# A change to a kernel

A Trainium2 kernel in raw Bass. Each change is traced through the code before it is run; then its result is given, and at the end why.

## The inputs

From the reference program:

~~~python
kernel_name = 'mk_adaln_ffn_d1_seqx_r2_032373'
_drawn_inputs = setup_inputs
def setup_inputs(seed: int=0):
    np.random.seed(seed)
    _w = jnp.asarray
    def _rec_inputs():
        import jax
        import jax.numpy as jnp
        _rk = jax.random.key(seed)
        x = -0.000125 + 0.9999 * jax.random.normal(jax.random.fold_in(_rk, 1), (2, 2048, 512), jnp.float32)
        _lenS = 2048 - jax.random.randint(jax.random.fold_in(_rk, 7), (2,), 0, max(1, 2048 // 4) + 1, jnp.int32)
        _lenS2 = 2048 - jax.random.randint(jax.random.fold_in(_rk, 8), (2,), 0, max(1, 2048 // 4) + 1, jnp.int32)
        cond_1024 = jax.random.uniform(jax.random.fold_in(_rk, 11), (2, 512), jnp.float32, 0.0, 0.999927)
        return (x, cond_1024)
    x, cond_1024 = _rec_inputs()
    def _L0_cond_setup():
        import jax, jax.numpy as jnp
        import numpy as np
        DT = 0.001
        key = jax.random.key(seed)
        k1, k2 = jax.random.split(key)
        inputs = jax.random.normal(k1, (16, 1024, 512), dtype=jnp.float32)
        initial_state = jax.random.uniform(k2, (16, 512), dtype=jnp.float32)
        return {'inputs': inputs, 'initial_state': initial_state}
    _L0_cond_all = _L0_cond_setup()
    _L0_cond_in = {k: v for k, v in _L0_cond_all.items() if k in ()}
    del _L0_cond_all
    def _L0_ffn_setup():
        import jax, jax.numpy as jnp
        import numpy as np
        B, S, D = (4, 1024, 512)
        N_EXPERTS, EXPERT_SIZE = (16, 128)
        WIDTH = N_EXPERTS * EXPERT_SIZE
        key = jax.random.key(seed)
        k_x, k_w1, k_w2, k_g = jax.random.split(key, 4)
        x = jax.random.normal(k_x, (B, S, D), dtype=jnp.float32)
        w1 = jax.random.normal(k_w1, (D, WIDTH), dtype=jnp.float32) / np.sqrt(D).astype(np.float32)
        b1 = jnp.zeros((WIDTH,), dtype=jnp.float32)
        w2 = jax.random.normal(k_w2, (WIDTH, D), dtype=jnp.float32) / np.sqrt(WIDTH).astype(np.float32)
        b2 = jnp.zeros((D,), dtype=jnp.float32)
        return {'x': x, 'w1': w1, 'b1': b1, 'w2': w2, 'b2': b2}
    _L0_ffn_all = _L0_ffn_setup()
    _L0_ffn_in = {k: v for k, v in _L0_ffn_all.items() if k in ('w1', 'b1', 'w2', 'b2')}
    del _L0_ffn_all
    return {'x': x, 'cond_1024': cond_1024, 'L0_ffn_w1': _L0_ffn_in['w1'], 'L0_ffn_b1': _L0_ffn_in['b1'], 'L0_ffn_w2': _L0_ffn_in['w2'], 'L0_ffn_b2': _L0_ffn_in['b2']}
def setup_inputs(seed=0):
    import zlib
    import numpy as np
    out = dict(_drawn_inputs(seed))
    spreads = {'L0_ffn_b1': (0.0, 0.8), 'L0_ffn_b2': (0.0, 0.8)}
    factors = {}
    for name, (base, spread) in spreads.items():
        noise = np.random.default_rng([zlib.crc32(name.encode()), seed]).standard_normal(out[name].shape)
        drawn = base * np.exp(spread * noise) if base else spread * noise
        out[name] = jnp.asarray(drawn.astype(out[name].dtype))
    for name, factor in factors.items():
        out[name] = (out[name] * factor).astype(out[name].dtype)
    return out
~~~

## The kernel

This version passes the check below. Parts that the changes do not touch are left out, as marked.

~~~python
from contextlib import ExitStack
import numpy as np
import concourse.bass as bass
from concourse import mybir
ALU = mybir.AluOpType
ACT = mybir.ActivationFunctionType
AXIS = mybir.AxisListType
F32 = mybir.dt.float32
BF16 = mybir.dt.bfloat16
I32 = mybir.dt.int32
P = 128
DT = 0.001
PER_DT = float(np.float32(1.0 / float(np.float32(DT))))
def spike_ffn(nc, x, x_turned, cond, cond_cols, w1, w_pairs, b1_cols, b2, out):
    B, S, D = x.shape
    F = w1.shape[1]
    BLK = S // P
    DC = D // P
    FC = F // P
    NE = B * DC
    ROWS = B * S
    XQ = 4
    TQ = BLK // XQ
    XH = 8
    TH = BLK // XH
    WQ = 4
    STRIP = 32
    STRIPS = P // STRIP
# ... lines 29 to 35 stand in the diff
    out_rows = out.rearrange("b s d -> (b s) d")
    x_rows = x.rearrange("b s d -> (b s) d")
    x_sixteen = x_turned.rearrange("b d (k t) -> (b d k) t", t=BLK)
    def piece(q):
        return slice(q * TQ, (q + 1) * TQ)
    with ExitStack() as ctx:
        def sb(name, shape, dt=F32):
            return ctx.enter_context(nc.sbuf_tensor(name, shape, dt))
        def sem(name):
            return ctx.enter_context(nc.semaphore(name))
        def psum(name):
            return ctx.enter_context(nc.psum_tensor(name, [P, 512], F32))
        x_sb = [sb(f"x_sb{b}", [P, BLK, D]) for b in range(B)]
        w_sb = sb("w_sb", [P, FC, 2, D])
        w1_sb = sb("w1_sb", [P, DC, F])
        total_two = [sb(f"total_two{b}", [P, TH, D]) for b in range(B)]
        total = [sb(f"total{b}", [P, D]) for b in range(B)]
        block_sum = sb("block_sum", [P, B, DC, P + 1])
        under = [sb(f"under{b}", [P, DC, P]) for b in range(B)]
        idle_part = sb("idle_part", [P, D])
# ... lines 56 to 67 stand in the diff
        b1_col = sb("b1_col", [P, FC])
        relu_b1 = sb("relu_b1", [P, FC])
        minus_relu_b1 = sb("minus_relu_b1", [P, FC])
        start_c = sb("start_c", [P, NE])
        goal = sb("goal", [P, 2, NE])
        half_ulp = sb("half_ulp", [P, 2, NE])
        start_t = sb("start_t", [P, 2, NE])
        below = sb("below", [P, 2, NE])
        theta_p = sb("theta_p", [P, 2, NE])
        theta_q = sb("theta_q", [P, 2, NE])
        theta_c = sb("theta_c", [P, 2, NE])
        theta = sb("theta", [P, 2, NE])
        theta_sum = sb("theta_sum", [P, 2, NE])
# ... lines 81 to 108 stand in the diff
        from_general = sb("from_general", [P, 1], I32)
        general_x = sb("general_x", [P, D])
        to_general = sb("to_general", [P, 1], I32)
# ... lines 112 to 120 stand in the diff
        table_hidden = w_sb[:, :, 0, :]
        w2_sb = w_sb[:, :, 1, :]
# ... lines 123 to 139 left out
        own_at_i = sb("own_at_i", [P, 1], I32)
        own_token = sb("own_token", [P, 1])
        is_last = sb("is_last", [P, 1])
        ps_turn = psum("ps_turn")
        ps_met = psum("ps_met")
# ... lines 145 to 152 stand in the diff
        x_in = [[sem(f"x_in{b}_{h}") for h in range(XH)] for b in range(B)]
        w_in = [sem(f"w_in{m}") for m in range(FC)]
# ... lines 155 to 159 left out
        const_ready = sem("const_ready")
# ... lines 161 to 174 left out
        sums_ready = sem("sums_ready")
        idle_part_cleared = sem("idle_part_cleared")
        b2_first_in = sem("b2_first_in")
        idle_part_ready = sem("idle_part_ready")
# ... lines 179 to 191 stand in the diff
        odd_ready = sem("odd_ready")
        checks_summed = sem("checks_summed")
        redo_ready = sem("redo_ready")
        strip_first_ready = sem("strip_first_ready")
        strips_summed = sem("strips_summed")
# ... lines 197 to 203 stand in the diff
        hidden_summed = sem("hidden_summed")
        hidden_ready = sem("hidden_ready")
# ... lines 206 to 223 left out
        def over(ap, n):
            return ap.rearrange("p (t o) -> p t o", o=1).to_broadcast([P, ap.shape[1], n])
        def along(ap, m):
            return ap.rearrange("p (o k) -> p o k", o=1).to_broadcast([P, m, ap.shape[1]])
        def own(b):
            return slice(b * DC, (b + 1) * DC)
# ... lines 230 to 233 left out
        def _(sp):
# ... lines 235 to 262 left out
            sp.dma_start(b2_row[:, :], b2.rearrange("(o d) -> o d", o=1).to_broadcast([P, D])).then_inc(b2_in, 16)
            for i in range(WQ):
                part = slice(i * (F // WQ), (i + 1) * (F // WQ))
                sp.dma_start(w1_sb[:, :, part], w1.rearrange("(c p) f -> p c f", p=P)[:, :, part]).then_inc(w1_in[i], 16)
# ... lines 267 to 273 stand in the diff
            sp.wait_ge(singles_scattered, 16 * NE)
            sp.wait_ge(general_scattered, 16)
        @block.gpsimd
        def _(pool):
            steps = [0]
            def chain(ins):
                steps[0] += 1
                ins.then_inc(pool_step, 1)
                pool.wait_ge(pool_step, steps[0])
# ... lines 283 to 301 stand in the diff
                for c in range(DC):
                    col = b * DC + c
                    pool.indirect_dma_start(out=rates[:, col, :], out_offset=None, in_=x_sixteen,
                                            in_offset=bass.IndirectOffsetOnAxis(ap=sixteen_at[:, col:col + 1], axis=0)
# ... lines 306 to 310 left out
            def add_idle(b, begin, end):
                for t in range(begin, end):
                    last = pool.tensor_tensor(x_sb[b][:, t, :], x_sb[b][:, t, :], idle_row[:, :], ALU.add)
# ... lines 314 to 324 stand in the diff
            for b in range(B):
                if b == 1:
                    pool.wait_ge(general_listed, 1)
                    pool.indirect_dma_start(out=general_x[:, :], out_offset=None, in_=x_rows,
                                            in_offset=bass.IndirectOffsetOnAxis(ap=from_general[:, :], axis=0)
                                            ).then_inc(general_got, 16)
                pool.wait_ge(idle_stored[b], 16 * XQ)
                for c in range(DC):
                    col = b * DC + c
# ... lines 334 to 341 left out
            with pool.If(redo > 1):
                pool.wait_ge(singles_scattered, 16 * NE)
                pool.wait_ge(general_scattered, 16)
                pool.dma_start(own_init, cond.rearrange("(o b) d -> o b d", o=1).to_broadcast([P, B, D])).then_inc(
                    again_init_in, 16)
                for b in range(B):
                    with pool.Fori(1, redo) as tile:
                        pool.wait_ge(again_at_ready, tile + b * BLK)
                        pool.sem_inc(passed, 1)
# ... lines 351 to 353 left out
                        pool.wait_ge(again_row_ready, tile + b * BLK)
                        pool.sem_inc(passed, 1)
# ... lines 356 to 359 left out
                        pool.wait_ge(again_scattered, tile * 16 + b * BLK * 16)
                        pool.sem_inc(passed, 1)
                    pool.sem_inc(passed, 1)
                pool.sem_inc(passed, 1)
        @block.scalar
        def _(act):
            steps = [0]
            def chain(ins):
                steps[0] += 1
                ins.then_inc(act_step, 1)
                act.wait_ge(act_step, steps[0])
            act.dma_start(b1_col[:, :], b1_cols).then_inc(b1_in, 16)
            def table_chunk(m, part):
                act.wait_ge(w_in[m], 16)
# ... lines 374 to 379 stand in the diff
                               ACT.Copy).then_inc(sums_ready, 1)
# ... lines 381 to 385 left out
            for c in range(1, DC):
                table_chunk(0, slice(c * P, (c + 1) * P))
            for half in range(2):
                table_chunk(1, slice(half * 2 * P, (half + 1) * 2 * P))
            for m in range(2, FC):
                table_chunk(m, slice(0, D))
                if m == 6:
# ... lines 393 to 402 stand in the diff
                               bias=b1_col[:, m:m + 1], scale=PER_DT).then_inc(ready, 1)
            for m in range(FC):
                relu_hidden(m, hidden_summed, m + 1, hidden_ready)
                if 1 <= m <= DC:
                    act.activation(table_row[m - 1], ps_table[m - 1][:, :], ACT.Copy).then_inc(table_rows_ready, 1)
            act.wait_ge(redo_ready, 1)
            redo = redo_count(act)
            with act.If(redo > 1):
                for b in range(B):
                    with act.Fori(1, redo) as tile:
                        act.wait_ge(again_spk_turned, tile + b * BLK)
                        act.activation(spk_t[:, :, :], ps_small[:, :].rearrange("p (c k) -> p c k", c=DC),
                                       ACT.Copy).then_inc(again_spk_copied, 1)
# ... lines 416 to 418 left out
                    act.sem_inc(passed, 1)
                act.sem_inc(passed, 1)
            act.sem_inc(passed, 1)
        @block.vector
        def _(dve):
            steps = [0]
            def chain(ins):
                steps[0] += 1
                ins.then_inc(dve_step, 1)
                dve.wait_ge(dve_step, steps[0])
            dve.memset(idle_part[:, :], 0.0).then_inc(idle_part_cleared, 1)
            chain(dve.memset(token_keep[:, :], 1.0))
            dve.memset(token_keep[:, :].rearrange("p (g k) -> p g k", k=BLK)[:, :, 0:1], 0.0)
# ... lines 432 to 437 stand in the diff
                dve.tensor_scalar(minus_relu_b1[:, :], b1_col[:, :], -1.0, 0.0, ALU.mult, ALU.min).then_inc(b1_ready, 1)
                dve.wait_ge(w_in[0], 16)
                weights = table_hidden[:, 0, 0:P]
                chain(dve.tensor_scalar(weights, weights, PER_DT, b1_col[:, 0:1], ALU.mult, ALU.add))
# ... lines 442 to 455 left out
            def rise_levels():
                dve.wait_ge(start_in, 16)
                chain(dve.tensor_copy(start_t[:, :, :], along(start_c[:, :], 2)))
                chain(dve.tensor_tensor(below[:, :, :], start_t[:, :, :], goal[:, :, :], ALU.subtract))
                chain(dve.tensor_tensor(below[:, :, :], below[:, :, :], half_ulp[:, :, :], ALU.add))
                dve.tensor_scalar(theta_p[:, :, :], below[:, :, :], -(1.0 - 2.0 ** -24), None, ALU.mult)
                chain(dve.tensor_scalar(theta_q[:, :, :], below[:, :, :], -1.0, None, ALU.mult))
                chain(dve.scalar_tensor_tensor(out=theta[:, :, :], in0=theta_q[:, :, :], scalar=2.0 ** -24 * (1 + 2.0 ** -10),
                                               in1=theta_q[:, :, :], op0=ALU.mult, op1=ALU.add))
                for guess in (theta_q, theta_p):
                    chain(dve.tensor_tensor(theta_c[:, :, :], guess[:, :, :], start_t[:, :, :], ALU.add))
# ... lines 467 to 476 stand in the diff
            def block_totals(b, begin, end):
# ... lines 478 to 488 left out
            def find_blocks(b):
                mine = own(b)
                dve.wait_ge(totals_summed, b + 1)
                chain(dve.tensor_tensor(under[b][:, :, :], ps_turn[:, :].rearrange("p (c k) -> p c k", c=DC),
                                        over(theta_sum[:, 0, mine], P), ALU.is_lt))
                dve.sem_inc(blocks_compared, 1)
# ... lines 495 to 511 stand in the diff
                dve.wait_ge(sixteen_got[b], 16 * DC)
                chain(dve.tensor_scalar(flat, flat, 0.0, DT, ALU.max, ALU.mult))
# ... lines 514 to 567 stand in the diff
                chain(dve.tensor_scalar(under_zero[:, :], start_c[:, :], 0.0, None, ALU.is_lt))
# ... lines 569 to 585 stand in the diff
                chain(dve.tensor_tensor(redo_f[:, :], ps_checks[:, 1:2], crowd[:, :], ALU.add))
                chain(dve.tensor_scalar(redo_f[:, :], redo_f[:, :], 0.5, float(BLK), ALU.is_gt, ALU.mult))
                dve.tensor_scalar(redo_i[:, :], redo_f[:, :], 1.0, None, ALU.add).then_inc(redo_ready, 1)
            def add_idle(b, begin, end):
                dve.wait_ge(idle_copied, 1)
                tokens = x_sb[b][:, begin:end, :]
                last = dve.tensor_tensor(tokens, tokens, along(ps_idle[:, :], end - begin), ALU.add)
                if end % TQ == 0:
                    last.then_inc(idle_added[b][end // TQ - 1], 1)
# ... lines 595 to 605 left out
            block_totals(0, 6, XH)
# ... lines 607 to 644 stand in the diff
            chain(dve.tensor_tensor(general_x[:, :], general_x[:, :], b2_row[:, :], ALU.add))
# ... lines 646 to 655 left out
            def again_spikes(b, tile):
                dve.sem_inc(again_at_ready, 1)
                dve.wait_ge(again_got, tile * 16 + b * BLK * 16)
# ... lines 659 to 668 left out
                dve.sem_inc(again_spk_ready, 1)
# ... lines 670 to 672 left out
                dve.wait_ge(again_out_summed, tile + b * BLK)
                loop_chain(dve.tensor_tensor(own_row, ps_out[:, :], b2_row[:, :], ALU.add))
                loop_chain(dve.tensor_tensor(own_row, own_row, own_x, ALU.add))
                dve.sem_inc(again_row_ready, 1)
                dve.wait_ge(again_scattered, tile * 16 + b * BLK * 16)
# ... lines 678 to 683 left out
            with dve.If(redo > 1):
                dve.wait_ge(again_init_in, 16)
                for b in range(B):
# ... lines 687 to 700 left out
                    dve.sem_inc(passed, 1)
                dve.sem_inc(passed, 1)
            dve.sem_inc(passed, 1)
        @block.tensor
        def _(pe):
# ... lines 706 to 709 left out
            def table_part(m, begin, end):
                if m == 0 and end == 1:
                    pe.wait_ge(first_columns_ready, 1)
                else:
                    pe.wait_ge(table_hidden_ready, parts_ready(m, end))
                if m == 0:
                    pe.wait_ge(w2_first_in, 16)
                for c in range(begin, end):
                    last = pe.matmul(ps_table[c][:, :], table_hidden[:, m, c * P:(c + 1) * P], w2_sb[:, m, :],
                                     start=(m == 0), stop=(m == FC - 1))
                if end == DC:
                    last.then_inc(table_summed, 1)
            def table_chunk(m):
                table_part(m, 0, DC)
# ... lines 724 to 736 left out
            def join_strips():
                pe.wait_ge(strips_copied, 1)
                pe.wait_ge(strip_first_ready, 1)
                pe.matmul(ps_idle[:, :], strip_first[:, 0:1].to_broadcast([P, P]), idle_base[:, :],
                          start=True, stop=True).then_inc(idle_summed, 1)
            def sum_totals(b):
                pe.wait_ge(totals_ready, b + 1)
                if b > 0:
                    pe.wait_ge(sums_ready, b)
                else:
                    pe.wait_ge(const_ready, 4)
                for c in range(DC):
# ... lines 749 to 785 stand in the diff
                        pe.wait_ge(ready, base + m - 1)
                    for c in range(DC):
                        last = pe.matmul(ps_hidden[m % 2][:, 0:P], w1_sb[:, c, m * P:(m + 1) * P],
                                         spk_t[:, c, :], start=(c == 0), stop=(c == DC - 1))
                    yield last
            def second_layer(ready, base):
                for m in range(FC):
                    pe.wait_ge(ready, base + m + 1)
                    last = pe.matmul(ps_out[:, :], hidden[m], w2_sb[:, m, :], start=(m == 0), stop=(m == FC - 1))
# ... lines 795 to 800 left out
            table_part(1, 0, 2)
            table_part(1, 2, DC)
            for m in range(2, 6):
                table_chunk(m)
            sum_totals(0)
            for m in range(6, 9):
                table_chunk(m)
            table_chunk(9)
# ... lines 809 to 832 stand in the diff
            for last in first_layer(hidden_ready, 0):
                last.then_inc(hidden_summed, 1)
            sum_checks()
            second_layer(hidden_ready, 0).then_inc(out_summed, 1)
            pe.wait_ge(redo_ready, 1)
            redo = redo_count(pe)
            with pe.If(redo > 1):
                pe.wait_ge(row_ready, 1)
                for b in range(B):
                    for c in range(DC):
                        pe.transpose(ps_turn[:, c * P:(c + 1) * P], block_sum[:, b, c, 0:P], ident[:, :])
                    for c in range(DC):
                        last = pe.transpose(ps_met[:, c * P:(c + 1) * P], block_sum[:, b, c, 1:P + 1], ident[:, :])
                    last.then_inc(again_turned, 1)
                    with pe.Fori(1, redo) as tile:
                        pe.wait_ge(again_spk_ready, tile + b * BLK)
                        for c in range(DC):
                            last = pe.transpose(ps_small[:, c * P:(c + 1) * P], own_spk[:, c * P:(c + 1) * P], ident[:, :])
                        last.then_inc(again_spk_turned, 1)
                        pe.wait_ge(again_spk_copied, tile + b * BLK)
                        base = tile * FC + (b * BLK * FC - FC)
                        for last in first_layer(again_hidden_ready, base):
                            last.then_inc(again_hidden_summed, 1)
                        second_layer(again_hidden_ready, base).then_inc(again_out_summed, 1)
                    pe.sem_inc(passed, 1)
                pe.sem_inc(passed, 1)
            pe.sem_inc(passed, 1)
def kernel(**inputs):
# ... lines 861 to 865 left out
    B, S, D = x.shape
# ... lines 867 to 885 left out
~~~

## The check

Each version is built for the chip and then run in the instruction-level simulator with its race detector on. The run must end, and the outputs must be finite and agree with the reference within bounds. A version can fail by a data race, a semaphore race, a deadlock, NaN or inf, wrong values, a read of memory that it has not written, or a refusal by the build. The simulator fills memory that was never written with NaN and refuses most reads of bytes that still belong to an earlier tile. The race detector takes semaphore waits and drains, with what follows from them, as order. Queue order serves between TensorE's matmuls and transposes, except in the row-tile case below; on another engine it does not order a compute instruction's write after an earlier compute instruction's read, whatever the distance. It also counts as data races, when nothing orders them, two engines on one PSUM bank and 32-partition quadrant, reads included; two matmuls from different row tiles of one tiling mode into one bank and quadrant; and two Pool instructions in which different Q7 cores both read or both write the same 16 partitions, the cores being counted from each operand's start partition. A wait on an engine's compute instruction covers its earlier compute instructions. Most reads of SBUF or PSUM bytes last written under another tensor's name are refused, padding included.

## Change 1, to the kernel above

~~~diff
--- before.py
+++ after.py
@@ -29,7 +29,7 @@
     BY_HAND = 9
     WARM = 8
     FAR = 4.0 * ROWS
-    NOT_FIRST = 1024.0
+    NEVER = 1.0e30
     assert BLK == 16 and D == 512 and B == 2 and F == 2048
     x_blk = x.rearrange("b (p t) d -> b p t d", t=BLK)
     out_blk = out.rearrange("b (p t) d -> b p t d", t=BLK)
@@ -56,12 +56,20 @@
         idle_base = sb("idle_base", [P, D])
         idle_row = sb("idle_row", [P, D])
         b2_row = sb("b2_row", [P, D])
-        weigh = sb("weigh", [P, 7 * P], BF16)
-        same = sb("same", [P, D], BF16)
-        hot = sb("hot", [P, NE, P])
+        block_hot = [sb(f"block_hot{b}", [P, DC, P], BF16) for b in range(B)]
+        block_hot_t = [sb(f"block_hot_t{b}", [P, DC, P], BF16) for b in range(B)]
+        token_under = sb("token_under", [P, NE, BLK + 1], BF16)
+        token_hot = sb("token_hot", [P, NE, BLK], BF16)
+        many = [sb(f"many{b}", [P, BLK]) for b in range(B)]
+        many_run = [sb(f"many_run{b}", [P, BLK], BF16) for b in range(B)]
+        grid = [sb(f"grid{b}", [P, 2 * BLK], BF16) for b in range(B)]
+        member = [sb(f"member{b}", [P, DC, P], BF16) for b in range(B)]
+        facts = sb("facts", [P, NE, 3], BF16)
         spk_t = sb("spk_t", [P, DC, P])
         ident = sb("ident", [P, P])
-        upper = sb("upper", [P, P])
+        ident_b = sb("ident_b", [P, P], BF16)
+        ones_b = sb("ones_b", [P, P], BF16)
+        upper_b = sb("upper_b", [P, P], BF16)
         up_to = sb("up_to", [P, P])
         ones = sb("ones", [P, P])
         token_keep = sb("token_keep", [P, DC * BLK], BF16)
@@ -81,28 +89,24 @@
         part_i = sb("part_i", [P, 1], I32)
         strip_i = sb("strip_i", [P, 1], I32)
         strip_first = sb("strip_first", [P, 1])
-        slot_i = sb("slot_i", [P, P], I32)
-        slot_name = sb("slot_name", [P, P])
+        name_i = sb("name_i", [P, P + 1], I32)
+        name_f = sb("name_f", [P, P + 1])
+        block_name = name_f[:, 0:P]
+        slot_name = name_f[:, 1:P + 1]
         sixteen_i = sb("sixteen_i", [P, NE], I32)
         sixteen_f = sb("sixteen_f", [P, NE])
         blocks_under = sb("blocks_under", [P, NE])
         sum_at = sb("sum_at", [P, NE])
         sixteen_at = sb("sixteen_at", [P, NE], I32)
-        some = sb("some", [P, NE])
-        valid = sb("valid", [P, NE])
-        far = sb("far", [P, NE])
-        token_base = sb("token_base", [P, NE])
+        batch_row = sb("batch_row", [P, NE])
         rates = sb("rates", [P, NE, BLK])
         climb = sb("climb", [P, NE, BLK])
-        under_16 = sb("under_16", [P, NE, BLK])
         tokens_under = sb("tokens_under", [P, NE])
-        token = sb("token", [P, NE])
+        slot_part = sb("slot_part", [P, DC, BLK])
+        count_part = sb("count_part", [P, NE, BLK])
         met = sb("met", [P, NE])
-        is_first = sb("is_first", [P, NE])
-        leads = sb("leads", [P, NE])
-        single = sb("single", [P, NE])
-        leads_run = sb("leads_run", [P, NE])
         slot = sb("slot", [P, NE])
+        row_at = sb("row_at", [P, NE])
         not_single = sb("not_single", [P, NE])
         to_single = sb("to_single", [P, NE], I32)
         none_far = sb("none_far", [P, 1])
@@ -112,9 +116,9 @@
         over_two = sb("over_two", [P, NE])
         under_zero = sb("under_zero", [P, NE])
         checks = sb("checks", [P, 2])
+        slot_count = sb("slot_count", [P, 1])
+        slot_place = sb("slot_place", [P, 2])
         slot_row = sb("slot_row", [P, 1])
-        slot_rows = sb("slot_rows", [P, B])
-        diagonal = sb("diagonal", [P, P])
         crowd = sb("crowd", [P, 1])
         redo_f = sb("redo_f", [P, 1])
         redo_i = sb("redo_i", [P, 1], I32)
@@ -145,8 +149,10 @@
         ps_small = psum("ps_small")
         ps_idle = psum("ps_idle")
         ps_table = [psum(f"ps_table{c}") for c in range(DC)]
-        ps_spread = [ps_met, ps_turn]
-        ps_slots = ps_met
+        ps_counts = [ps_met[:, b * BLK:(b + 1) * BLK] for b in range(B)]
+        ps_before = [ps_met[:, 2 * BLK + b:2 * BLK + b + 1] for b in range(B)]
+        ps_back = ps_met[:, 4 * BLK:4 * BLK + NE * 2 * BLK].rearrange("p (e k) -> p e k", e=NE)
+        ps_rows = ps_met[:, 4 * BLK + NE * 2 * BLK:4 * BLK + NE * 2 * BLK + 3]
         ps_hidden = [ps_turn, ps_small]
         ps_out = ps_table[0]
         ps_checks = ps_table[DC - 1]
@@ -179,13 +185,16 @@
         sixteen_listed = sem("sixteen_listed")
         sixteen_got = [sem(f"sixteen_got{b}") for b in range(B)]
         token_ready = sem("token_ready")
-        token_spread = sem("token_spread")
-        met_counted = sem("met_counted")
-        leads_ready = sem("leads_ready")
-        leads_before = sem("leads_before")
-        slot_ready = sem("slot_ready")
-        hot_ready = sem("hot_ready")
-        slots_found = sem("slots_found")
+        blocks_picked = sem("blocks_picked")
+        blocks_turned = sem("blocks_turned")
+        blocks_copied = sem("blocks_copied")
+        tokens_counted = sem("tokens_counted")
+        general_run = sem("general_run")
+        general_before = sem("general_before")
+        general_numbered = sem("general_numbered")
+        given_back = sem("given_back")
+        members_ready = sem("members_ready")
+        rows_summed = sem("rows_summed")
         singles_listed = sem("singles_listed")
         general_listed = sem("general_listed")
         general_got = sem("general_got")
@@ -197,7 +206,7 @@
         strips_copied = sem("strips_copied")
         idle_summed = sem("idle_summed")
         idle_copied = sem("idle_copied")
-        reading_psum = sem("reading_psum")
+        adding = sem("adding")
         idle_added = [[sem(f"idle_added{b}_{q}") for q in range(XQ)] for b in range(B)]
         idle_stored = [sem(f"idle_stored{b}") for b in range(B)]
         spk_ready = sem("spk_ready")
@@ -267,7 +276,7 @@
             def store_idle(b, q):
                 sp.wait_ge(idle_added[b][q], 1)
                 sp.dma_start(out_blk[b, :, piece(q), :], x_sb[b][:, piece(q), :]).then_inc(idle_stored[b], 16)
-            for b, q in ((0, 0), (0, 3), (0, 1), (0, 2), (1, 3), (1, 0), (1, 1), (1, 2)):
+            for b, q in ((0, 0), (0, 1), (0, 2), (0, 3), (1, 3), (1, 0), (1, 2), (1, 1)):
                 store_idle(b, q)
             for b in range(B):
                 sp.wait_ge(idle_stored[b], 16 * XQ)
@@ -283,19 +292,20 @@
             chain(pool.memset(ones[:, :], 1.0))
             pool.sem_inc(ones_ready, 1)
             chain(pool.memset(ident[:, :], 0.0))
-            chain(pool.memset(weigh[:, :], NOT_FIRST))
+            chain(pool.memset(ident_b[:, :], 0.0))
+            chain(pool.memset(ones_b[:, :], 1.0))
             pool.iota(part_i[:, :], pattern=[[1, 1]], base=0, channel_multiplier=1).then_inc(const_ready, 1)
-            pool.iota(slot_i[:, :], pattern=[[1, P]], base=1, channel_multiplier=0).then_inc(const_ready, 1)
+            pool.iota(name_i[:, :], pattern=[[1, P + 1]], base=0, channel_multiplier=0).then_inc(const_ready, 1)
             pool.iota(sixteen_i[:, :], pattern=[[P * P, NE]], base=0, channel_multiplier=P).then_inc(const_ready, 1)
             pool.affine_select(out=up_to[:, :], in_=ones[:, :], compare_op=ALU.is_ge, fill=0.0, base=0,
                                pattern=[[1, P]], channel_multiplier=-1).then_inc(const_ready, 1)
             pool.wait_ge(first_columns_ready, 1)
             pool.affine_select(out=ident[:, :], in_=ident[:, :], compare_op=ALU.not_equal, fill=1.0, base=0,
                                pattern=[[-1, P]], channel_multiplier=1).then_inc(const_ready, 1)
-            pool.affine_select(out=upper[:, :], in_=ones[:, :], compare_op=ALU.is_gt, fill=0.0, base=0,
+            pool.affine_select(out=ident_b[:, :], in_=ident_b[:, :], compare_op=ALU.not_equal, fill=1.0, base=0,
+                               pattern=[[-1, P]], channel_multiplier=1).then_inc(const_ready, 1)
+            pool.affine_select(out=upper_b[:, :], in_=ones_b[:, :], compare_op=ALU.is_gt, fill=0.0, base=0,
                                pattern=[[1, P]], channel_multiplier=-1).then_inc(const_ready, 1)
-            pool.affine_select(out=weigh[:, :], in_=weigh[:, :], compare_op=ALU.is_gt, fill=1.0, base=3 * P,
-                               pattern=[[-1, 7 * P]], channel_multiplier=1).then_inc(const_ready, 1)
             last_row = pool.to_reg(ROWS - 1)
             for b in range(B):
                 pool.wait_ge(sixteen_listed, b + 1)
@@ -314,11 +324,7 @@
                     if t % TQ == TQ - 1:
                         last.then_inc(idle_added[b][t // TQ], 1)
             pool.wait_ge(idle_copied, 1)
-            pool.wait_ge(reading_psum, 1)
-            add_idle(0, 12, 14)
-            pool.wait_ge(reading_psum, 2)
-            add_idle(0, 14, 16)
-            pool.wait_ge(reading_psum, 3)
+            pool.wait_ge(adding, 1)
             add_idle(1, 12, 16)
             add_idle(1, 8, 12)
             pool.wait_ge(singles_listed, 1)
@@ -374,6 +380,10 @@
                 weights = table_hidden[:, m, part]
                 chain(act.activation(weights, weights, ACT.Relu, bias=b1_col[:, m:m + 1], scale=PER_DT))
                 act.activation(weights, weights, ACT.Identity, bias=minus_relu_b1[:, m:m + 1]).then_inc(table_hidden_ready, 1)
+            def copy_blocks(b):
+                act.wait_ge(blocks_turned, b + 1)
+                act.activation(block_hot_t[b][:, :, :], ps_small[:, :].rearrange("p (c k) -> p c k", c=DC),
+                               ACT.Copy).then_inc(blocks_copied, 1)
             def copy_sums(b):
                 act.wait_ge(blocks_compared, b + 1)
                 act.activation(block_sum[:, b, :, 1:P + 1], ps_turn[:, :].rearrange("p (c k) -> p c k", c=DC),
@@ -393,10 +403,13 @@
                     copy_sums(0)
                 if m == 11:
                     copy_sums(1)
+                if m == 14:
+                    copy_blocks(0)
             act.wait_ge(strips_summed, 1)
             act.activation(idle_base[:, :], ps_idle[:, :], ACT.Copy).then_inc(strips_copied, 1)
             act.wait_ge(idle_summed, 1)
             act.activation(idle_row[:, :], ps_idle[:, :], ACT.Copy).then_inc(idle_copied, 1)
+            copy_blocks(1)
             def relu_hidden(m, summed, count, ready):
                 act.wait_ge(summed, count)
                 act.activation(hidden[m], ps_hidden[m % 2][:, 0:P], ACT.Relu,
@@ -432,6 +445,11 @@
             for n in range(2):
                 dve.memset(goal[:, n, :], n + 1.0)
                 dve.memset(half_ulp[:, n, :], (n + 1.0) * 2.0 ** -25)
+            dve.memset(token_under[:, :, 0:1], 1.0)
+            dve.memset(token_under[:, :, BLK:BLK + 1], 0.0)
+            dve.memset(facts[:, :, 0:1], 1.0)
+            for b in range(B):
+                dve.memset(batch_row[:, own(b)], float(b * S))
             chain(dve.memset(block_sum[:, :, :, 0:1], 0.0))
             def first_columns():
                 dve.wait_ge(b1_in, 16)
@@ -467,10 +485,11 @@
                     chain(dve.tensor_tensor(theta_c[:, :, :], theta_c[:, :, :], goal[:, :, :], ALU.is_ge))
                     chain(dve.copy_predicated(theta[:, :, :], theta_c[:, :, :].bitcast(I32), guess[:, :, :]))
                 chain(dve.tensor_scalar(theta_sum[:, :, :], theta[:, :, :], PER_DT, None, ALU.mult))
-                chain(dve.tensor_scalar(some[:, :], theta[:, 0, :], 0.0, None, ALU.is_gt))
+                chain(dve.tensor_scalar(theta_c[:, 0, :], theta[:, 0, :], 0.0, NEVER, ALU.is_le, ALU.mult))
+                chain(dve.tensor_tensor(theta_sum[:, 0, :], theta_sum[:, 0, :], theta_c[:, 0, :], ALU.add))
             def names():
                 dve.wait_ge(const_ready, 3)
-                chain(dve.tensor_copy(slot_name[:, :], slot_i[:, :]))
+                chain(dve.tensor_copy(name_f[:, :], name_i[:, :]))
                 chain(dve.tensor_copy(sixteen_f[:, :], sixteen_i[:, :]))
                 chain(dve.tensor_scalar(strip_i[:, :], part_i[:, :], STRIP - 1, None, ALU.bitwise_and))
                 dve.tensor_scalar(strip_first[:, :], strip_i[:, :], 0.0, None, ALU.is_equal).then_inc(strip_first_ready, 1)
@@ -495,17 +514,15 @@
                 chain(dve.tensor_reduce(blocks_under[:, mine], under[b][:, :, :], AXIS.X, ALU.add))
                 dve.scalar_tensor_tensor(out=sixteen_at[:, mine], in0=blocks_under[:, mine], scalar=float(P - 1),
                                          in1=sixteen_f[:, mine], op0=ALU.min, op1=ALU.add).then_inc(sixteen_listed, 1)
-            def find_bases(b):
+            def find_sums(b):
                 mine = own(b)
                 dve.wait_ge(sums_ready, b + 1)
-                chain(dve.scalar_tensor_tensor(out=valid[:, mine], in0=blocks_under[:, mine], scalar=P - 0.5,
-                                               in1=some[:, mine], op0=ALU.is_lt, op1=ALU.mult))
                 chain(dve.scalar_tensor_tensor(out=under[b][:, :, :], in0=under[b][:, :, :], scalar=DT,
                                                in1=block_sum[:, b, :, 1:P + 1], op0=ALU.mult, op1=ALU.mult))
-                dve.tensor_scalar(far[:, mine], valid[:, mine], -FAR, FAR + 1.0 + b * S, ALU.mult, ALU.add)
                 chain(dve.tensor_reduce(sum_at[:, mine], under[b][:, :, :], AXIS.X, ALU.max))
-                chain(dve.scalar_tensor_tensor(out=token_base[:, mine], in0=blocks_under[:, mine], scalar=float(BLK),
-                                               in1=far[:, mine], op0=ALU.mult, op1=ALU.add))
+            def pick_blocks(b):
+                dve.tensor_tensor(block_hot[b][:, :, :], over(blocks_under[:, own(b)], P), along(block_name, DC),
+                                  ALU.is_equal).then_inc(blocks_picked, 1)
             def find_tokens(b):
                 mine = own(b)
                 flat = rates[:, mine, :].rearrange("p e t -> p (e t)")
@@ -514,54 +531,53 @@
                 chain(dve.tensor_tensor_scan(climb[:, mine, :].rearrange("p e t -> p (e t)"), token_keep[:, :], flat, 0.0,
                                              ALU.mult, ALU.add))
                 chain(dve.tensor_tensor(climb[:, mine, :], climb[:, mine, :], over(sum_at[:, mine], BLK), ALU.add))
-                chain(dve.tensor_tensor(under_16[:, mine, :], climb[:, mine, :], over(theta[:, 0, mine], BLK), ALU.is_lt))
-                chain(dve.tensor_reduce(tokens_under[:, mine], under_16[:, mine, :], AXIS.X, ALU.add))
-                chain(dve.scalar_tensor_tensor(out=token[:, mine], in0=tokens_under[:, mine], scalar=BLK - 1.0,
-                                               in1=token_base[:, mine], op0=ALU.min, op1=ALU.add))
+                chain(dve.tensor_tensor(token_under[:, mine, 1:BLK], climb[:, mine, 0:BLK - 1],
+                                        over(theta[:, 0, mine], BLK - 1), ALU.is_lt))
+                chain(dve.tensor_tensor(token_hot[:, mine, :], token_under[:, mine, 0:BLK], token_under[:, mine, 1:BLK + 1],
+                                        ALU.subtract))
                 dve.sem_inc(token_ready, 1)
-            def count_met(b):
-                dve.wait_ge(token_spread, b + 1)
-                dve.wait_ge(const_ready, 7)
-                if b == B - 1:
-                    dve.sem_inc(reading_psum, 1)
-                for c in range(DC):
-                    col = b * DC + c
-                    chain(dve.scalar_tensor_tensor(out=same[:, :], in0=ps_spread[b][:, :], scalar=token[:, col:col + 1],
-                                                   in1=weigh[:, (3 - c) * P:(7 - c) * P], op0=ALU.is_equal, op1=ALU.mult,
-                                                   accum_out=met[:, col:col + 1]))
-                dve.sem_inc(met_counted, 1)
-            def find_leads(b):
-                mine = own(b)
-                chain(dve.scalar_tensor_tensor(out=is_first[:, mine], in0=met[:, mine], scalar=NOT_FIRST - 0.5,
-                                               in1=valid[:, mine], op0=ALU.is_lt, op1=ALU.mult))
-                chain(dve.scalar_tensor_tensor(out=leads[:, mine], in0=met[:, mine], scalar=1.5,
-                                               in1=is_first[:, mine], op0=ALU.is_gt, op1=ALU.mult))
-                chain(dve.tensor_tensor_scan(leads_run[:, mine], ones[:, 0:DC], leads[:, mine], 0.0, ALU.mult, ALU.add))
-                dve.sem_inc(leads_ready, 1)
+            def find_general(b):
+                dve.wait_ge(tokens_counted, b + 1)
+                chain(dve.tensor_scalar(many[b][:, :], ps_counts[b], 1.5, None, ALU.is_gt))
+                chain(dve.tensor_tensor_scan(many_run[b][:, :], ones[:, 0:BLK], many[b][:, :], 0.0, ALU.mult, ALU.add))
+                chain(dve.tensor_copy(grid[b][:, BLK:2 * BLK], ps_counts[b]))
+                dve.sem_inc(general_run, 1)
+            def number_general(b):
+                dve.wait_ge(general_before, b + 1)
+                chain(dve.scalar_tensor_tensor(out=grid[b][:, 0:BLK], in0=many_run[b][:, :], scalar=ps_before[b],
+                                               in1=many[b][:, :], op0=ALU.add, op1=ALU.mult))
+                dve.sem_inc(general_numbered, 1)
             def find_slots(b):
                 mine = own(b)
-                dve.wait_ge(leads_before, b + 1)
-                chain(dve.scalar_tensor_tensor(out=slot[:, mine], in0=leads_run[:, mine], scalar=ps_small[:, b:b + 1],
-                                               in1=leads[:, mine], op0=ALU.add, op1=ALU.mult))
-                chain(dve.tensor_tensor(hot[:, mine, :], over(slot[:, mine], P), along(slot_name[:, :], DC), ALU.is_equal))
-                dve.sem_inc(hot_ready, 1)
-            def list_singles():
-                chain(dve.tensor_tensor(single[:, :], is_first[:, :], leads[:, :], ALU.subtract))
-                chain(dve.tensor_scalar(not_single[:, :], single[:, :], -FAR, FAR - 1.0, ALU.mult, ALU.add))
-                dve.tensor_tensor(to_single[:, :], token[:, :], not_single[:, :], ALU.add).then_inc(singles_listed, 1)
+                dve.wait_ge(given_back, b + 1)
+                chain(dve.tensor_tensor(slot_part[:, :, :], ps_back[:, mine, 0:BLK], token_hot[:, mine, :], ALU.mult))
+                chain(dve.tensor_reduce(slot[:, mine], slot_part[:, :, :], AXIS.X, ALU.add))
             def first_spikes():
-                dve.wait_ge(slots_found, 1)
-                chain(dve.tensor_tensor(spk_t[:, :, :], over(token[:, own(0)], P), along(ps_slots[:, 0:P], DC), ALU.is_equal))
+                chain(dve.tensor_tensor(spk_t[:, :, :], over(slot[:, own(0)], P), along(slot_name, DC), ALU.is_equal))
             def second_spikes():
-                dve.wait_ge(slots_found, 2)
                 for c in range(DC):
-                    last = dve.scalar_tensor_tensor(out=spk_t[:, c, :], in0=ps_slots[:, P:2 * P],
-                                                    scalar=token[:, DC + c:DC + c + 1], in1=spk_t[:, c, :],
-                                                    op0=ALU.is_equal, op1=ALU.add)
+                    last = dve.scalar_tensor_tensor(out=spk_t[:, c, :], in0=slot_name, scalar=slot[:, DC + c:DC + c + 1],
+                                                    in1=spk_t[:, c, :], op0=ALU.is_equal, op1=ALU.add)
                     if c < DC - 1:
                         last.then_inc(dve_step, 1)
                 steps[0] += DC - 1
                 last.then_inc(spk_ready, 1)
+            def list_singles():
+                chain(dve.tensor_tensor(count_part[:, :, :], ps_back[:, :, BLK:2 * BLK], token_hot[:, :, :], ALU.mult))
+                chain(dve.tensor_reduce(met[:, :], count_part[:, :, :], AXIS.X, ALU.add))
+                chain(dve.tensor_reduce(tokens_under[:, :], token_under[:, :, 1:BLK], AXIS.X, ALU.add))
+                chain(dve.scalar_tensor_tensor(out=row_at[:, :], in0=blocks_under[:, :], scalar=float(BLK),
+                                               in1=tokens_under[:, :], op0=ALU.mult, op1=ALU.add))
+                chain(dve.tensor_scalar(not_single[:, :], met[:, :], 1.0, FAR, ALU.not_equal, ALU.mult))
+                chain(dve.tensor_tensor(row_at[:, :], row_at[:, :], batch_row[:, :], ALU.add))
+                dve.tensor_tensor(to_single[:, :], row_at[:, :], not_single[:, :], ALU.add).then_inc(singles_listed, 1)
+            def find_members():
+                for b in range(B):
+                    chain(dve.tensor_tensor(member[b][:, :, :], over(slot[:, own(b)], P), along(slot_name, DC), ALU.is_equal))
+                    chain(dve.tensor_scalar(facts[:, own(b), 1:2].rearrange("p e o -> p (e o)"), blocks_under[:, own(b)],
+                                            float(b * P), None, ALU.add))
+                chain(dve.tensor_copy(facts[:, :, 2:3].rearrange("p e o -> p (e o)"), tokens_under[:, :]))
+                dve.sem_inc(members_ready, 1)
             def find_odd():
                 dve.tensor_tensor(over_two[:, :].rearrange("p (b c) -> p b c", b=B), block_sum[:, :, :, P],
                                   theta_sum[:, 1, :].rearrange("p (b c) -> p b c", b=B), ALU.is_ge)
@@ -569,17 +585,18 @@
                 chain(dve.tensor_tensor(over_two[:, :], over_two[:, :], under_zero[:, :], ALU.add))
                 chain(dve.tensor_reduce(checks[:, 1:2], over_two[:, :], AXIS.X, ALU.add))
             def count_crowd():
-                chain(dve.tensor_tensor(checks[:, 0:1], leads_run[:, DC - 1:DC], leads_run[:, NE - 1:NE], ALU.add))
+                chain(dve.tensor_tensor(checks[:, 0:1], many_run[0][:, BLK - 1:BLK], many_run[1][:, BLK - 1:BLK], ALU.add))
                 dve.sem_inc(odd_ready, 1)
             def list_general():
-                for b in range(B):
-                    chain(dve.scalar_tensor_tensor(out=diagonal[:, :], in0=ps_slots[:, b * P:(b + 1) * P], scalar=1.0,
-                                                   in1=ident[:, :], op0=ALU.mult, op1=ALU.mult, accum_out=slot_rows[:, b:b + 1]))
-                chain(dve.tensor_tensor(slot_row[:, :], slot_rows[:, 0:1], slot_rows[:, 1:2], ALU.add))
-                chain(dve.tensor_scalar(none_far[:, :], slot_row[:, :], 0.5, FAR, ALU.is_lt, ALU.mult))
-                dve.tensor_scalar(from_general[:, :], slot_row[:, :], -1.0, 0.0, ALU.add, ALU.max)
-                dve.scalar_tensor_tensor(out=to_general[:, :], in0=slot_row[:, :], scalar=-1.0, in1=none_far[:, :],
-                                         op0=ALU.add, op1=ALU.add).then_inc(general_listed, 1)
+                dve.wait_ge(rows_summed, 1)
+                chain(dve.tensor_scalar(slot_count[:, :], ps_rows[:, 0:1], 1.0, None, ALU.max))
+                chain(dve.reciprocal(slot_count[:, :], slot_count[:, :]))
+                chain(dve.tensor_scalar(slot_place[:, :], ps_rows[:, 1:3], slot_count[:, 0:1], None, ALU.mult))
+                chain(dve.tensor_scalar(none_far[:, :], ps_rows[:, 0:1], 0.5, FAR, ALU.is_lt, ALU.mult))
+                chain(dve.scalar_tensor_tensor(out=slot_row[:, :], in0=slot_place[:, 0:1], scalar=float(BLK),
+                                               in1=slot_place[:, 1:2], op0=ALU.mult, op1=ALU.add))
+                dve.tensor_copy(from_general[:, :], slot_row[:, :])
+                dve.tensor_tensor(to_general[:, :], slot_row[:, :], none_far[:, :], ALU.add).then_inc(general_listed, 1)
             def judge():
                 dve.wait_ge(checks_summed, 1)
                 chain(dve.tensor_scalar(crowd[:, :], ps_checks[:, 0:1], P + 0.5, None, ALU.is_gt))
@@ -607,38 +624,40 @@
             idle_by_hand(5)
             block_totals(1, 0, 1)
             find_blocks(0)
+            pick_blocks(0)
             idle_by_hand(6)
             block_totals(1, 1, 3)
             idle_by_hand(7)
             block_totals(1, 3, 5)
-            find_bases(0)
+            find_sums(0)
             block_totals(1, 5, 6)
             idle_by_hand(8)
             block_totals(1, 6, XH)
             find_blocks(1)
             find_tokens(0)
-            find_bases(1)
-            count_met(0)
-            find_leads(0)
-            dve.wait_ge(idle_copied, 1)
-            dve.sem_inc(reading_psum, 1)
+            pick_blocks(1)
+            find_general(0)
+            find_sums(1)
+            number_general(0)
+            find_slots(0)
+            first_spikes()
+            find_tokens(1)
+            find_general(1)
+            number_general(1)
+            find_slots(1)
+            second_spikes()
+            dve.sem_inc(adding, 1)
             add_idle(0, 0, 4)
-            find_tokens(1)
-            find_slots(0)
-            count_met(1)
-            find_leads(1)
-            first_spikes()
-            find_slots(1)
-            dve.sem_inc(reading_psum, 1)
             add_idle(0, 4, 8)
-            second_spikes()
             add_idle(0, 8, 12)
+            add_idle(0, 12, 16)
+            list_singles()
+            find_members()
             add_idle(1, 0, 4)
-            add_idle(1, 4, 8)
-            list_singles()
-            list_general()
             find_odd()
             count_crowd()
+            list_general()
+            add_idle(1, 4, 8)
             judge()
             dve.wait_ge(general_got, 16)
             dve.wait_ge(b2_in, 16)
@@ -749,37 +768,43 @@
                     last = pe.matmul(ps_turn[:, c * P:(c + 1) * P], total[b][:, c * P:(c + 1) * P], up_to[:, :],
                                      start=True, stop=True)
                 last.then_inc(totals_summed, 1)
-            def spread_tokens(b):
+            def turn_blocks(b):
+                pe.wait_ge(blocks_picked, b + 1)
+                if b == 0:
+                    pe.wait_ge(const_ready, 6)
+                else:
+                    pe.wait_ge(blocks_copied, b)
+                for c in range(DC):
+                    last = pe.matmul(ps_small[:, c * P:(c + 1) * P], block_hot[b][:, c, :], ident_b[:, :], start=True, stop=True)
+                last.then_inc(blocks_turned, 1)
+            def count_tokens(b):
                 pe.wait_ge(token_ready, b + 1)
-                if b == 0:
-                    pe.wait_ge(const_ready, 5)
-                else:
-                    pe.wait_ge(sums_ready, B)
                 for c in range(DC):
-                    col = b * DC + c
-                    last = pe.transpose(ps_spread[b][:, c * P:(c + 1) * P], token[:, col:col + 1].to_broadcast([P, P]), ident[:, :])
-                last.then_inc(token_spread, 1)
-            def count_leads(b):
-                pe.wait_ge(leads_ready, b + 1)
-                pe.wait_ge(const_ready, 6)
-                last = pe.matmul(ps_small[:, b:b + 1], upper[:, :], leads_run[:, (b + 1) * DC - 1:(b + 1) * DC],
-                                 start=True, stop=(b == 0))
+                    last = pe.matmul(ps_counts[b], block_hot[b][:, c, :], token_hot[:, b * DC + c, :],
+                                     start=(c == 0), stop=(c == DC - 1))
+                last.then_inc(tokens_counted, 1)
+            def count_before(b):
+                pe.wait_ge(general_run, b + 1)
+                pe.wait_ge(const_ready, 7)
+                last = pe.matmul(ps_before[b], upper_b[:, :], many_run[b][:, BLK - 1:BLK], start=True, stop=(b == 0))
                 if b > 0:
-                    last = pe.matmul(ps_small[:, b:b + 1], ones[:, :], leads_run[:, DC - 1:DC], start=False, stop=True)
-                last.then_inc(leads_before, 1)
+                    last = pe.matmul(ps_before[b], ones_b[:, :], many_run[0][:, BLK - 1:BLK], start=False, stop=True)
+                last.then_inc(general_before, 1)
+            def give_back(b):
+                pe.wait_ge(general_numbered, b + 1)
+                pe.wait_ge(blocks_copied, b + 1)
+                for c in range(DC):
+                    last = pe.matmul(ps_back[:, b * DC + c, :], block_hot_t[b][:, c, :], grid[b][:, :], start=True, stop=True)
+                last.then_inc(given_back, 1)
+            def sum_rows():
+                pe.wait_ge(members_ready, 1)
+                for e in range(NE):
+                    last = pe.matmul(ps_rows, member[e // DC][:, e % DC, :], facts[:, e, :], start=(e == 0), stop=(e == NE - 1))
+                last.then_inc(rows_summed, 1)
             def sum_checks():
                 pe.wait_ge(odd_ready, 1)
                 pe.wait_ge(table_rows_ready, DC)
                 pe.matmul(ps_checks[:, 0:2], ones[:, :], checks[:, :], start=True, stop=True).then_inc(checks_summed, 1)
-            def find_slots(b):
-                pe.wait_ge(hot_ready, b + 1)
-                if b == 0:
-                    pe.wait_ge(met_counted, 1)
-                for c in range(DC):
-                    col = b * DC + c
-                    last = pe.matmul(ps_slots[:, b * P:(b + 1) * P], token[:, col:col + 1].to_broadcast([P, P]),
-                                     hot[:, col, :], start=(c == 0), stop=(c == DC - 1))
-                last.then_inc(slots_found, 1)
             def first_layer(ready, base):
                 for m in range(FC):
                     if m >= 2:
@@ -809,24 +834,25 @@
             table_part(10, 0, 3)
             sum_totals(1)
             table_part(10, 3, DC)
-            table_chunk(11)
-            spread_tokens(0)
+            table_part(11, 0, 3)
+            turn_blocks(0)
+            table_part(11, 3, DC)
+            count_tokens(0)
             add_strips(0, FC - BY_HAND + 1)
+            count_before(0)
             table_part(12, 0, 1)
             join_strips()
-            table_part(12, 1, 3)
-            count_leads(0)
-            table_part(12, 3, DC)
-            table_part(13, 0, 3)
-            spread_tokens(1)
-            table_part(13, 3, DC)
-            find_slots(0)
-            table_part(14, 0, 3)
-            count_leads(1)
-            table_part(14, 3, DC)
-            table_part(15, 0, 1)
-            find_slots(1)
-            table_part(15, 1, DC)
+            give_back(0)
+            turn_blocks(1)
+            table_part(12, 1, DC)
+            count_tokens(1)
+            table_part(13, 0, 1)
+            count_before(1)
+            table_part(13, 1, 2)
+            give_back(1)
+            table_part(13, 2, DC)
+            table_chunk(14)
+            table_chunk(15)
             pe.wait_ge(spk_ready, 1)
             for i in range(WQ):
                 pe.wait_ge(w1_in[i], 16)
~~~

### Trace

1. The diff by hunk.
- Constant: `NOT_FIRST` becomes `NEVER`.
- SBUF: `weigh`, `same`, `hot`, `upper` go. `block_hot`, `block_hot_t`, `token_under`, `token_hot`, `many`, `many_run`, `grid`, `member`, `facts`, `ident_b`, `ones_b`, `upper_b`, `name_i`, `name_f` and small tensors arrive.
- PSUM: `ps_counts`, `ps_before`, `ps_back` and `ps_rows` are all views of `ps_met`.
- Semaphores: new ones from `blocks_picked` to `rows_summed`; `reading_psum` becomes `adding`.
- SP: store order.
- Pool: constants, and fewer idle adds.
- ACT: `copy_blocks`.
- DVE: memsets, `rise_levels`, `names`, the new finder functions, new call order.
- PE: `turn_blocks`, `count_tokens`, `count_before`, `give_back`, `sum_rows` defined; new call order.

2. Space and columns. `ps_counts` takes columns 0..31, `ps_before` 32 and 33, `ps_back` starts at 64 and has 8*32 = 256 columns to 319, `ps_rows` takes 320..322. All lie inside the 512 of one bank. In SBUF, `weigh` 1792 bytes, `same` 1024 and `hot` 4096 leave, with `upper`, `under_16` and `diagonal` at 512 each, against 6144 bytes for the three families of one-hots plus roughly 3 KiB of small ones. Growth is small.

3. Pool constants. The increments of `const_ready` are three iotas (1..3), `up_to` 4, `ident` 5, `ident_b` 6, `upper_b` 7. `turn_blocks(0)` waits for 6, `count_before` for 7 and `names` for 3. `ones_b` comes from a chained memset ahead of all of them. Each wait covers what it reads.

4. Do the new reads find written bytes? `token_under` columns 0 and 16 come from DVE memsets, which precede the final `chain(dve.memset(block_sum...))`; columns 1..15 come from `find_tokens`. `facts` column 0 is a memset, columns 1 and 2 are written in `find_members`. `grid` columns 16..31 come from `find_general`, 0..15 from `number_general`. `batch_row` is filled for both batches. Nothing is read unwritten.

5. Do groups in the `ps_met` bank clear each other's bits? The Trainium skill's PSUM page says that a `first_mm` clears bits, not data, over the bank and written quadrants. `count_tokens` issues c = 0..3 back to back, `count_before(1)` its two matmuls back to back, and `give_back` has only single-matmul groups. No group is open when another starts, so finished data stay.

6. PE against DVE on `ps_met`.
- `count_before(0)` waits `general_run` 1, sent after both DVE reads of `ps_counts[0]`.
- `give_back(0)` waits `general_numbered` 1, sent after `ps_before[0]` is read.
- `count_tokens(1)` waits `token_ready` 2. On DVE that follows `find_slots(0)`, whose read of `ps_back` is chained.
- `count_before(1)` and `give_back(1)` wait for value 2 of the same pair.
- `list_singles` reads `ps_back` after `given_back` 2; no called PE function touches that bank in the meantime.
Every exchange is ordered.

7. `ps_small` and `ps_turn`. `turn_blocks(1)` waits `blocks_copied` 1, so ACT has read batch 0. `give_back(1)` waits `blocks_copied` 2, so `first_layer` may overwrite `ps_small`. For `ps_turn`, the same wait on ACT covers the earlier `copy_sums(1)`, and `spk_ready` covers DVE's comparison.

8. Can the middle stretch lock? ACT does `copy_blocks(0)` after chunk 14. It needs `turn_blocks(0)`, which PE issues after `table_part(11, 0, 3)`, and so ACT chunks to 11 only. `join_strips` needs ACT's copy after chunk 15; PE is at part 12 and has already sent `blocks_turned` 1. `copy_blocks(1)` needs `blocks_turned` 2, sent after `give_back(0)`, which needs `blocks_copied` 1 (already sent by ACT) and `general_numbered` 1 from DVE. `number_general(0)` needs only `count_before(0)`, issued before `join_strips`. This stretch advances.

9. DVE tail. After `second_spikes`, `adding` releases Pool, which adds to batch 1 blocks 8..15 while DVE covers batch 0 and batch 1 blocks 0..7: disjoint. Then come `list_singles`, `find_members` (`members_ready` to 1), `find_odd`, `count_crowd` (`odd_ready` to 1), `list_general`.

10. `list_general` begins with `dve.wait_ge(rows_summed, 1)`. Who increments it? Only `last.then_inc(rows_summed, 1)` inside PE's `def sum_rows()`. Who calls `sum_rows()`? The new PE sequence reads `table_part(10, 3, DC)`, `table_part(11, 0, 3)`, `turn_blocks(0)`, ..., `give_back(1)`, `table_part(13, 2, DC)`, `table_chunk(14)`, `table_chunk(15)`, `pe.wait_ge(spk_ready, 1)`, the `w1_in` waits. The unchanged lines then follow: the `first_layer` loop, `sum_checks()`, `second_layer(...)`, `pe.wait_ge(redo_ready, 1)`. No call stands there.

11. Could a call hide in left-out lines? Those lines are not in any hunk, so they are the same as in the previous version, where neither `sum_rows` nor `rows_summed` existed. A call there is impossible. The hunk header gives 25 new lines, and the printed ones count to 25 (three context, nineteen call lines, three for the waits), so nothing is missing from it.

12. Follow the stop. `rows_summed` stays 0. DVE halts in `list_general`; `general_listed` stays 0, so Pool halts at `pool.wait_ge(general_listed, 1)`. `judge` is never reached, `redo_ready` stays 0, and PE and ACT halt on `wait_ge(redo_ready, 1)`. SP halts on `wait_ge(general_scattered, 16)`. No engine can free DVE, whatever the timing.

13. Remaining operands. `ps_before[b]` is a pointer scalar, and those do not count as a PSUM tensor input. `block_hot` and `ident_b` are both BF16; the facts reach 256 at most, exact in BF16. The scan writing `many_run` in BF16 is the one place where a builder check might speak; the Trainium skill does not say.

14. Weighing. The accesses up to the DVE tail are ordered and initialised as traced. The wait for `rows_summed` has no executed increment on any schedule, so a hang is the forecast, ahead of the faint chance of a build refusal over the BF16 scan.

Verdict before the run: it deadlocks (chance of passing: 2 in 100).

### Result

The version deadlocked.

~~~text
DeadlockException: Deadlock detected!
simulate(): machine quiescent with 17 timeline(s) still parked — deadlock:
  core 0 I-106: parked on SemWait { wait: SyncWait { sync_type: semaphore, id: 190, ant_name: Some("idle_added1_1"), wait_mode: sem_ge_imm, wait_value: Some(1), wait_reg: None }, receive_overhead_ns: 0 }
  core 0 I-1414: parked on SemWait { wait: SyncWait { sync_type: semaphore, id: 178, ant_name: Some("redo_ready"), wait_mode: sem_ge_imm, wait_value: Some(1), wait_reg: None }, receive_overhead_ns: 12 }
  core 0 I-184: parked on SemWait { wait: SyncWait { sync_type: semaphore, id: 174, ant_name: Some("general_listed"), wait_mode: sem_ge_imm, wait_value: Some(1), wait_reg: None }, receive_overhead_ns: 8 }
  core 0 I-392: parked on SemWait { wait: SyncWait { sync_type: semaphore, id: 178, ant_name: Some("redo_ready"), wait_mode: sem_ge_imm, wait_value: Some(1), wait_reg: None }, receive_overhead_ns: 4 }
  core 0 I-834: parked on SemWait { wait: SyncWait { sync_type: semaphore, id: 172, ant_name: Some("rows_summed"), wait_mode: sem_ge_imm, wait_value: Some(1), wait_reg: None }, receive_overhead_ns: 7 }
[cut]
~~~

## Trying a fix

Step 10 names the fault: I-834 is parked on `rows_summed` for 1, incremented only inside the uncalled `sum_rows()`. The printed waits on `general_listed`, `redo_ready` and `idle_added1_1` follow from it; the message is cut. The repair must call `sum_rows()` once in PE's sequence.

~~~diff
--- before.py
+++ after.py
@@ -859,4 +859,5 @@
             for last in first_layer(hidden_ready, 0):
                 last.then_inc(hidden_summed, 1)
+            sum_rows()
             sum_checks()
             second_layer(hidden_ready, 0).then_inc(out_summed, 1)
~~~

PE reaches the call after `first_layer`, which needs only `spk_ready`, weights and ACT. `members_ready` comes after DVE's chained `ps_back` reads and before `rows_summed` is awaited, so no cycle forms and the `ps_met` write is ordered. The redo writes to that bank follow `redo_ready`. The rest risk is in values first used now: a place sum times `reciprocal` may miss an integer slightly, which matters only if the I32 conversion truncates. Chance of passing: 86 in 100.

The patched version passed the check.

The pass confirms that calling `sum_rows()` frees the wait and leaves the values within bounds (not run on a chip). The patch cures the fault and keeps the whole change. With it, `sum_checks()` and `second_layer` queue behind the wait on `members_ready`. Just after `sum_checks()` is another place, since `odd_ready` also precedes the wait in `list_general`. The run does not tell whether I32 conversion truncates.

## Why change 1 failed

The rule comes from the code: a wait needs an increment in an instruction that is issued, and a defined function issues nothing until it is called. Before the change `list_general` read `ps_slots` behind `slots_found`, whose increments sat in PE's `find_slots`, called for both batches.

A chip would hang too (not run): the Trainium skill's page on debugging hangs lists an unsatisfiable set of semaphore waits as a usual cause of a kernel hang.

The trace in hindsight. The forecast was right, by the real cause. Steps 10 and 11 decided it: the 25 lines of the PE hunk, recounted as 9 context and 16 added, hold no call of `sum_rows()`.

Step 12 is false in one place: "SP halts on `wait_ge(general_scattered, 16)`". SP halts earlier, in `store_idle(1, 1)`, at `sp.wait_ge(idle_added[b][q], 1)`, whose increment is in `add_idle(1, 4, 8)` behind the blocked `list_general()`.

Step 9 has the order that leads there wrong: it puts DVE's adds to batch 1 before `list_singles`, but `add_idle(1, 0, 4)` comes after `find_members()`, and `add_idle(1, 4, 8)` comes after `list_general()`.

The doubt in step 13 about the BF16 scan is settled for the build and the simulator, since the patched version passed. Step 11 inferred the content of left-out lines soundly: names new in this change cannot stand in unchanged lines.

To carry over. When a change adds helper functions that wrap an engine's instructions, check for each new semaphore that the function holding its increment is called in that engine's sequence, and not merely defined.
